# A change to a kernel

A Trainium2 kernel in raw Bass. Each change is traced through the code before it is run; then its result is given, and at the end why.

## The inputs

From the reference program:

~~~python
kernel_name = 'mk_macaron_d1_jaxref_r8_bf0d4b'
_drawn_inputs = setup_inputs
def setup_inputs(seed: int=0):
    np.random.seed(seed)
    _w = jnp.asarray
    def _L0_attn_setup():
        import jax, jax.numpy as jnp
        import numpy as np
        DIM = 128
        HEADS = 16
        HEAD_DIM = 64
        WINDOW = 64
        key = jax.random.key(seed)
        ks = jax.random.split(key, 9)
        s = lambda fan_in: 1.0 / np.sqrt(fan_in)
        x = jax.random.normal(ks[0], (2, 256, DIM), dtype=jnp.float32)
        W1 = jax.random.uniform(ks[1], (DIM, DIM), jnp.float32, -s(DIM), s(DIM))
        b1 = jax.random.uniform(ks[2], (DIM,), jnp.float32, -s(DIM), s(DIM))
        W2 = jax.random.uniform(ks[3], (DIM, DIM), jnp.float32, -s(DIM), s(DIM))
        b2 = jax.random.uniform(ks[4], (DIM,), jnp.float32, -s(DIM), s(DIM))
        Wg = jax.random.uniform(ks[5], (3 * HEADS * HEAD_DIM, DIM), jnp.float32, -s(DIM), s(DIM))
        bg = jax.random.uniform(ks[6], (3 * HEADS * HEAD_DIM,), jnp.float32, -s(DIM), s(DIM))
        Wo = jax.random.uniform(ks[7], (DIM, HEADS * HEAD_DIM), jnp.float32, -s(HEADS * HEAD_DIM), s(HEADS * HEAD_DIM))
        bo = jax.random.uniform(ks[8], (DIM,), jnp.float32, -s(HEADS * HEAD_DIM), s(HEADS * HEAD_DIM))
        return {'x': x, 'W1': W1, 'b1': b1, 'W2': W2, 'b2': b2, 'Wg': Wg, 'bg': bg, 'Wo': Wo, 'bo': bo}
    _L0_attn_in = _L0_attn_setup()
    def _L0_ffn_setup():
        import jax, jax.numpy as jnp
        import numpy as np
        DIM = 128
        HIDDEN = 384
        SCALE = 1.0 / 127.0
        def _dequant(w_int, dtype):
            return w_int.astype(dtype) * jnp.asarray(SCALE, dtype)
        key = jax.random.key(seed)
        k_x, k_g, k_u, k_d = jax.random.split(key, 4)
        x = jax.random.normal(k_x, (4, 256, DIM), dtype=jnp.float32)
        w_gate = jax.random.randint(k_g, (HIDDEN, DIM), -127, 128, dtype=jnp.int32)
        w_up = jax.random.randint(k_u, (HIDDEN, DIM), -127, 128, dtype=jnp.int32)
        w_down = jax.random.randint(k_d, (DIM, HIDDEN), -127, 128, dtype=jnp.int32)
        return {'x': x, 'w_gate': w_gate, 'w_up': w_up, 'w_down': w_down}
    _L0_ffn_in = _L0_ffn_setup()
    _d = {'L0_attn_x': _L0_attn_in['x'], 'L0_attn_W1': _L0_attn_in['W1'], 'L0_attn_b1': _L0_attn_in['b1'], 'L0_attn_W2': _L0_attn_in['W2'], 'L0_attn_b2': _L0_attn_in['b2'], 'L0_attn_Wg': _L0_attn_in['Wg'], 'L0_attn_bg': _L0_attn_in['bg'], 'L0_attn_Wo': _L0_attn_in['Wo'], 'L0_attn_bo': _L0_attn_in['bo'], 'L0_ffn_w_gate': _L0_ffn_in['w_gate'], 'L0_ffn_w_up': _L0_ffn_in['w_up'], 'L0_ffn_w_down': _L0_ffn_in['w_down']}
    _x0 = _d['L0_attn_x']
    _d['L0_attn_x'] = jax.random.normal(jax.random.fold_in(jax.random.key(seed), 1), (4, 1024, 128), dtype=_x0.dtype)
    del _x0
    return _d
def setup_inputs(seed=0):
    import zlib
    import numpy as np
    out = dict(_drawn_inputs(seed))
    spreads = {}
    factors = {'L0_attn_W1': 8.0,
     'L0_attn_b1': 8.0,
     'L0_attn_W2': 8.0,
     'L0_attn_b2': 8.0,
     'L0_attn_Wg': 8.0,
     'L0_attn_bg': 8.0,
     'L0_attn_Wo': 8.0,
     'L0_attn_bo': 8.0}
    for name, (base, spread) in spreads.items():
        noise = np.random.default_rng([zlib.crc32(name.encode()), seed]).standard_normal(out[name].shape)
        drawn = base * np.exp(spread * noise) if base else spread * noise
        out[name] = jnp.asarray(drawn.astype(out[name].dtype))
    for name, factor in factors.items():
        out[name] = (out[name] * factor).astype(out[name].dtype)
    return out
~~~

## The kernel

This version passes the check below. Parts that the changes do not touch are left out, as marked.

~~~python
from contextlib import ExitStack
import concourse.bass as bass
from concourse import mybir
F32 = mybir.dt.float32
F32R = mybir.dt.float32r
BF16 = mybir.dt.bfloat16
I32 = mybir.dt.int32
ALU = mybir.AluOpType
ACT = mybir.ActivationFunctionType
AX = mybir.AxisListType
P = 128
BANK = 512
MASKED = -3.0e38
EPS = 1e-5
class Tally:
    def __init__(self, sem, events, step=1):
        self.sem, self.events, self.step = sem, list(events), step
        self.per_pass = len(self.events) * step
    def after(self, event, turn):
        return (turn + 1) * self.per_pass + (self.events.index(event) + 1) * self.step
    def before(self, event, turn):
        return turn * self.per_pass + (self.events.index(event) + 1) * self.step
def macaron(nc, x, w1t, b1, w2t, b2, wqkvt, bqk, bv, wot, bo, wgatet, wupt, wdownt, out):
    TOK, D = x.shape
    BATCH, N = 4, TOK // 4
    DH, WINDOW = 64, 64
    PAIRS = wot.shape[0] // P
    TURNS = BATCH * PAIRS
    HID = wgatet.shape[1]
    HB = HID // P
    FS = 1.0 / 127.0
    CH = 512
    CHUNKS = TOK // CH
    CT = CH // P
    assert D == P and N == 1024 and CH == BANK
    STEPS = N // P
# ... lines 37 to 42 left out
    T_LAG, PV_LAG = 3, 5
    HEADS = "AB"
    SCORE = (0, 2)
    TRANSPOSED = (4, 5)
    ATTEND = 6
    MISC = 7
    ATTEND_AT = {5: 0, 7: 1, 1: 2, 3: 3}
    OUTPUTS = {6: "o0", 0: "o1", 2: "o2", 4: "o3"}
    JOBS = {1: "v0", 2: "k0", 3: "v1", 4: "k1", 5: "q0", 6: "q1"}
    FIRST = {"k0": 4, "k1": 5, "q0": 6, "q1": 3}
    JOB_ORDER = list(JOBS.values())
    T_BANK = {"ln1": 1, "ln2": 7}
    DOWN = 0
    WORK = 7
    hidden_keys = [(q * P + WINDOW, w) for q, w in zip(at_step, width)]
    EARLY = [lo >= BANK for lo, _ in hidden_keys]
    with ExitStack() as ctx:
        def sb(name, shape, dt=F32):
            return ctx.enter_context(nc.sbuf_tensor(name, shape, dt))
        def sem(name):
            return ctx.enter_context(nc.semaphore(name))
# ... lines 64 to 71 left out
        bo_row = sb("bo_row", [1, P])
        ones_row = sb("ones_row", [1, P])
        bo_all = sb("bo_all", [P, P])
        wo_sb = sb("wo_sb", [P, PAIRS, P])
# ... lines 76 to 78 left out
        h_sb = sb("h_sb", [P, TOK])
        probs = [sb(f"probs{c}", [P, 2, width[c]]) for c in range(STEPS)]
# ... lines 81 to 84 left out
        recips = sb("recips", [P, STEPS, 2])
        qt = [[sb(f"qt{r}{s}", [P, N], F32R) for s in range(2)] for r in range(2)]
        kt = [[sb(f"kt{r}{s}", [P, N], F32R) for s in range(2)] for r in range(2)]
        wq_sb = sb("wq_sb", [P, PAIRS * P])
        vs = [sb(f"vs{r}", [P, STEPS, P]) for r in range(2)]
        ends = {c: sb(f"ends{c}", [P, 2 * DH]) for c in range(STEPS) if shared[c]}
        vh = sb("vh", [P, STEPS - 1, P])
        attn = sb("attn", [P, STEPS // 2, 2 * P])
        hslot = [sb(f"hslot{r}", [P, N]) for r in range(2)]
        wslot = [sb(f"wslot{r}", [P, 3, P]) for r in range(2)]
        bslot = [sb(f"bslot{r}", [P, 2]) for r in range(2)]
        LNS = ["ln1", "ln2"]
        xn = {"ln1": [sb(f"xn_ln1{k}", [P, CT, D]) for k in range(2)], "ln2": [sb("xn_ln2", [P, CT, D])]}
# ... lines 98 to 100 left out
        veps = {ln: sb(f"veps_{ln}", [P, CT]) for ln in LNS}
        mhalf = sb("mhalf", [P, CT])
        xth = [sb(f"xth{k}", [P, 2, CH], F32R) for k in range(2)]
        gated = sb("gated", [P, HB, CH])
        hidden = [probst[k][:].rearrange("p t q -> p (t q)")[:, 0:HB * CH].rearrange("p (j n) -> p j n", j=HB) for k in range(2)]
        x2t = sb("x2t", [P, CH])
        y1 = sb("y1", [P, CH])
        iload = probs[1][:].rearrange("p h n -> p (h n)").bitcast(I32)
        bvx = vs[0]
        banks = ctx.enter_context(nc.psum_tensor("banks", [P, 8, BANK], F32))
        ints_loaded = sem("ints_loaded")
        x_loaded = [sem(f"x_loaded{k}") for k in range(3)]
        loaded = sem("loaded")
# ... lines 114 to 117 left out
        bq_scaled = sem("bq_scaled")
        bvx_ready = sem("bvx_ready")
        bo_done = sem("bo_done")
        stored = sem("stored")
        idle = sem("idle")
        table = sem("table")
        class Phase:
            pass
        def phase(name, lns):
            t = Phase()
            T = lambda n, ev, step=1: Tally(sem(f"{name}_{n}"), ev, step)
            t.stat = {ln: T(f"stat_{ln}", [f"{s}{k}" for s in "sa" for k in range(CT)]) for ln in lns}
            t.rstd = {ln: T(f"rstd_{ln}", ["e", "r"]) for ln in lns}
            t.norm = {ln: T(f"norm_{ln}", [f"n{k}" for k in range(CT)] if ln == "ln1" else ["n3"]) for ln in lns}
            t.tr = {ln: T(f"tr_{ln}", ["t"]) for ln in lns}
            t.copied = {ln: T(f"copied_{ln}", ["c"]) for ln in lns}
            t.xlo = T("xlo", ["l"])
            t.gu = T("gu", [f"g{j}" for j in range(HB)] + [f"u{j}" for j in range(HB)])
            t.silu = T("silu", [f"g{j}" for j in range(HB)])
            t.hid = T("hid", [f"h{j}" for j in range(HB)])
            t.down = T("down", ["d"])
            t.x1 = T("x1", ["x"])
            t.biased = T("biased", ["b"])
            t.m1 = T("m1", ["m"])
            t.y1 = T("y1", ["y"])
            t.m2 = T("m2", ["m"])
            t.h = T("h", ["h"])
            return t
        pa, pd = phase("a", LNS), phase("d", LNS[:1])
        T = lambda n, ev, step=1: Tally(sem(n), ev, step)
        by_head = [f"{c}{h}" for c in range(STEPS) for h in HEADS]
# ... lines 149 to 156 left out
        def taker(c, g):
            return int(g == 2) if c % 2 else g % 2
# ... lines 159 to 161 left out
        proj_qk = T("proj_qk", ["k0", "k1", "q0", "q1"])
# ... lines 163 to 166 left out
        wo_done = T("wo_done", ["o0", "o1", "o2", "o3"])
        wo_added = T("wo_added", ["o0", "o1", "o2", "o3"])
        halves = T("halves", HEADS, 16)
        slots = T("slots", ["h", "w", "q", "b"], 16)
        credits = {
            "sync": [slots, halves],
            "vector": [masked, maxed, inverted, taken[1], v_done, wo_added, qk_done],
            "scalar": [exped, taken[0], attn_out, qk_high],
            "tensor": [scored, turned, attended, proj_qk, proj_v, wo_done],
            "gpsimd": [normed],
        }
        for t in (pa, pd):
            credits["vector"] += [*t.stat.values(), t.xlo, t.hid, t.x1]
            credits["gpsimd"] += [*t.rstd.values(), t.norm["ln1"], t.biased]
            credits["tensor"] += [*t.tr.values(), t.gu, t.down, t.m1, t.m2]
            credits["scalar"] += [*t.copied.values(), t.silu, t.y1, t.h]
        credits["vector"] += [pa.norm["ln2"]]
        def done(eng, tally, event, t):
            if t >= 0:
                eng.wait_ge(tally.sem, tally.after(event, t))
        def chunk(t):
            return slice(t * CH, (t + 1) * CH)
        def give_credits(eng, name):
            for t in credits[name]:
                eng.sem_inc(t.sem, t.per_pass)
        def half(h):
            return slice(DH * h, DH * h + DH)
        def back(i, c, lag):
            return (i, c - lag) if c >= lag else (i - 1, c - lag + STEPS)
        def two_back(i, c):
            p = c // 2
            return (p - 2, i) if p >= 2 else (p + 2, i - 1)
        def last_pair(i, p):
            return (p - 1, i) if p else (STEPS // 2 - 1, i - 1)
        def job_turn(job, i):
            return i + 1 if job[0] in "kq" else i - 1 if job in ("o1", "o2", "o3") else i
        def runs(job, carry, more):
            return more if job[0] in "kq" else carry or job not in ("o1", "o2", "o3")
        block = ctx.enter_context(nc.Block())
        @block.sync
        def _(sp):
# ... lines 208 to 210 left out
            x_parts = [slice(0, CT), slice(CT, 2 * CT), slice(2 * CT, TOK // P)]
            sp.dma_start(resident[:, x_parts[0], :], x_src[:, x_parts[0], :]).then_inc(x_loaded[0], 16)
            for dst, src in ((iload[:, 0:HID], wgatet), (iload[:, HID:2 * HID], wupt),
                             (iload[:, 2 * HID:3 * HID].rearrange("p (j n) -> p j n", j=HB), wdownt.rearrange("(j p) n -> p j n", p=P))):
                sp.dma_start(dst, src).then_inc(ints_loaded, 16)
            for k in (1, 2):
                sp.dma_start(resident[:, x_parts[k], :], x_src[:, x_parts[k], :]).then_inc(x_loaded[k], 16)
            for dst, src in (
                (w1_sb[:], w1t), (w2_sb[:], w2t), (b1_sb[:], b1), (b2_sb[:], b2),
                (bqk_sb[:], bqk.rearrange("p (g t) -> p g t", t=2)), (bv_sb[:], bv),
                (wo_sb[:], wot.rearrange("(g p) n -> p g n", p=P)), (bo_row[:], bo), (wq_sb[:], wqkvt[:, 0:PAIRS * P]),
            ):
                sp.dma_start(dst, src).then_inc(loaded, 16)
            w_src = wqkvt.rearrange("p (t g n) -> p t g n", t=3, n=P)
            def load_slots(n, r):
                h_at = sp.snap((n // PAIRS) * N) if not isinstance(n, int) else 0
                g_at = sp.snap(n % PAIRS) if not isinstance(n, int) else n
                if not isinstance(n, int):
                    sp.wait_ge(proj_v.sem, proj_v.after("v1", n - 2))
                    sp.wait_ge(qk_done.sem, qk_done.after("q1", n - 2))
                if not (isinstance(n, int) and n == 0):
                    sp.wait_ge(slots.sem, slots.after("b", n - 1))
                sp.dma_start(hslot[r][:], h_sb[:, bass.ds(h_at, N)]).then_inc(slots.sem, 16)
                sp.dma_start(wslot[r][:, 1:3, :].unsqueeze(2), w_src[:, 1:3, bass.ds(g_at, 1), :]).then_inc(slots.sem, 16)
                sp.dma_start(wslot[r][:, 0:1, :], wq_sb[:].rearrange("p (g n) -> p g n", n=P)[:, bass.ds(g_at, 1), :]).then_inc(slots.sem, 16)
                sp.dma_start(bslot[r][:].unsqueeze(1), bqk_sb[:, bass.ds(g_at, 1), :]).then_inc(slots.sem, 16)
            sp.wait_ge(bq_scaled, 2)
            sp.wait_ge(pa.h.sem, pa.h.after("h", N // CH - 1))
            load_slots(0, 0)
            load_slots(1, 1)
            def value_halves(n, r):
                sp.wait_ge(v_done.sem, v_done.after("v1", n))
                sp.wait_ge(attended.sem, attended.after(STEPS // 2 - 1, n - 1))
                for h in range(2):
                    sp.dma_start(vh[half(h), :, half(h)], vs[r][0:DH, 1:STEPS, half(h)]).then_inc(halves.sem, 16)
            sp.wait_ge(zeroed, 1)
            sp.wait_ge(pa.h.sem, pa.h.after("h", CHUNKS - 1))
            with sp.Fori(0, TURNS // 2 - 1) as i:
                for r in range(2):
                    value_halves(i * 2 + r, r)
                    load_slots(i * 2 + 2 + r, r)
            for r in range(2):
                value_halves(TURNS - 2 + r, r)
            out_dst = out.rearrange("(k p) d -> p k d", p=P)
            with sp.Fori(0, CHUNKS) as t:
                at = sp.snap(t * CT)
                sp.wait_ge(pd.x1.sem, pd.x1.after("x", t))
                sp.dma_start(out_dst[:, bass.ds(at, CT), :], resident[:, bass.ds(at, CT), :]).then_inc(stored, 16)
            sp.wait_ge(stored, 16 * CHUNKS)
        @block.gpsimd
        def _(pool):
# ... lines 262 to 271 left out
            def rstd_of(ph, ln, t):
                done(pool, ph.stat[ln], f"a{CT - 1}", t)
                done(pool, ph.norm[ln], "n3", t - 3)
                pool.sem_inc(idle, 1)
                nc.gpsimd.tensor_scalar(veps[ln][:], mv[ln][t % 3][:, :, 1], EPS, None, ALU.add).then_inc(ph.rstd[ln].sem, 1)
                done(pool, ph.rstd[ln], "e", t)
                nc.gpsimd.tensor_tensor(rstd[ln][t % 3][:], veps[ln][:], mhalf[:], ALU.pow).then_inc(ph.rstd[ln].sem, 1)
            def layernorm(ph, t):
                done(pool, ph.rstd["ln1"], "r", t)
                done(pool, ph.tr["ln1"], "t", t - 2)
                pool.sem_inc(idle, 1)
                for k in range(CT):
                    nc.gpsimd.tensor_scalar(xn["ln1"][t % 2][:, k, :], xres[:, t * CH + k * D:t * CH + (k + 1) * D], mv["ln1"][t % 3][:, k, 0:1],
                                            rstd["ln1"][t % 3][:, k:k + 1], ALU.subtract, ALU.mult).then_inc(ph.norm["ln1"].sem, 1)
            def add_bias(t):
                if t == 0:
                    pool.wait_ge(bo_done, 2)
                done(pool, pa.norm["ln2"], "n3", t)
                here = xres[:, chunk(t)].rearrange("p (k d) -> p k d", d=D)
                nc.gpsimd.tensor_tensor(here, here, bo_all[:].unsqueeze(1).to_broadcast([P, CT, P]), ALU.add).then_inc(pa.biased.sem, 1)
            def feed_forward(ph):
                for t in range(3):
                    rstd_of(ph, "ln1", t)
                    if t < 2:
                        layernorm(ph, t)
                if ph is pa:
                    nc.gpsimd.memset(vh[:], 0.0).then_inc(zeroed, 1)
                for t in range(CHUNKS + 2):
                    if ph is pa and 0 <= t - 2 < CHUNKS:
                        rstd_of(pa, "ln2", t - 2)
                    if t + 2 < CHUNKS:
                        layernorm(ph, t + 2)
                    if ph is pa and 0 <= t - 2 < CHUNKS:
                        add_bias(t - 2)
                    if t + 3 < CHUNKS:
                        rstd_of(ph, "ln1", t + 3)
            feed_forward(pa)
            def normalise(c, i):
                pool.wait_ge(inverted.sem, inverted.after(c, i))
                pool.sem_inc(idle, 1)
                for h in range(2):
                    here = probs[c][:, h, 0:fulls[c] * P]
                    last = nc.gpsimd.tensor_scalar(here, here, recips[:, c, h:h + 1], None, ALU.mult)
                    if shared[c]:
                        last = nc.gpsimd.tensor_scalar(ends[c][:, half(h)], probs[c][:, h, fulls[c] * P:width[c]], recips[:, c, h:h + 1], None, ALU.mult)
                    last.then_inc(normed.sem, 1)
# ... lines 318 to 322 left out
        def _(act):
            give_credits(act, "scalar")
            def queries_keys(name, n, r, bank=MISC):
                kind, j = name[0], int(name[1])
                act.wait_ge(proj_qk.sem, proj_qk.after(name, n))
                nc.scalar.activation((qt if kind == "q" else kt)[r][0][:, j * BANK:(j + 1) * BANK], banks[:, bank, :], ACT.Identity,
                                     bias=bslot[r][:, 0:1] if kind == "q" else bslot[r][:, 1:2]).then_inc(qk_high.sem, 1)
            def copy_transposed(ph, ln, t):
                done(act, ph.tr[ln], "t", t)
                if ln == "ln1":
                    done(act, ph.gu, f"u{HB - 1}", t - 2)
                    nc.scalar.activation(xth[t % 2][:, 0, :], banks[:, T_BANK[ln], :], ACT.Copy).then_inc(ph.copied[ln].sem, 1)
                else:
                    done(act, ph.m1, "m", t - 1)
                    nc.scalar.activation(x2t[:], banks[:, T_BANK[ln], :], ACT.Copy).then_inc(ph.copied[ln].sem, 1)
            def silus(ph, t):
                for j in range(HB):
                    done(act, ph.gu, f"g{j}", t)
                    done(act, ph.hid, f"h{j}", t - 1)
                    nc.scalar.activation(gated[:, j, :], banks[:, 1 + j, :], ACT.Silu, scale=FS).then_inc(ph.silu.sem, 1)
            def inner(t):
                done(act, pa.m1, "m", t)
                done(act, pa.m2, "m", t - 1)
                nc.scalar.activation(y1[:], banks[:, T_BANK["ln2"], :], ACT.Silu, bias=b1_sb[:]).then_inc(pa.y1.sem, 1)
            def hidden_state(t):
                done(act, pa.m2, "m", t)
                nc.scalar.activation(h_sb[:, chunk(t)], banks[:, T_BANK["ln2"], :], ACT.Identity, bias=b2_sb[:]).then_inc(pa.h.sem, 1)
            def feed_forward(ph):
                if ph is pa:
                    copy_transposed(ph, "ln1", 0)
                for t in range(CHUNKS + 3):
                    if t < CHUNKS:
                        silus(ph, t)
                    if ph is pa and t == 0:
                        act.wait_ge(bo_done, 1)
                        nc.scalar.activation(bo_all[:], banks[:, WORK, 0:P], ACT.Copy).then_inc(bo_done, 1)
                    if ph is pa and 0 <= t - 3 < CHUNKS:
                        hidden_state(t - 3)
                    if t + 1 < CHUNKS:
                        copy_transposed(ph, "ln1", t + 1)
                    if ph is pa and 0 <= t - 2 < CHUNKS:
                        if t - 2 == CHUNKS - 1:
                            queries_keys("q0", 0, 0, FIRST["q0"])
                        copy_transposed(pa, "ln2", t - 2)
                        if t - 2 == CHUNKS - 2:
                            queries_keys("k0", 0, 0, FIRST["k0"])
                        if t - 2 == CHUNKS - 1:
                            queries_keys("q1", 0, 0, FIRST["q1"])
                        inner(t - 2)
                        if t - 2 == CHUNKS - 2:
                            queries_keys("k1", 0, 0, FIRST["k1"])
                        if t - 2 == CHUNKS - 1:
                            act.wait_ge(pa.y1.sem, pa.y1.after("y", t - 2))
                            nc.scalar.activation(spare[:], b1_sb[:], ACT.Exp, scale=0.0).then_inc(table, 1)
            feed_forward(pa)
            def exps(c, i):
                act.wait_ge(turned.sem, turned.after((c, groups[c] - 1), i - 1))
                for h in range(2):
                    act.wait_ge(maxed.sem, maxed.after(f"{c}{HEADS[h]}", i))
                    src = banks[:, SCORE[h]:SCORE[h] + 2, :].rearrange("p b n -> p (b n)")[:, 0:width[c]]
                    nc.scalar.activation(probs[c][:, h, :], src, ACT.Exp, bias=negmax[:, c, h:h + 1],
                                         accum_out=sums[:, c, h:h + 1]).then_inc(exped.sem, 1)
            def take(c, g, i):
                act.wait_ge(turned.sem, turned.after((c, g), i))
                act.wait_ge(attended.sem, attended.after(*two_back(i, c)))
                w = min(4, turns_in[c] - 4 * g)
                nc.scalar.activation(probst[c // 2 % 2][:, 4 * g:4 * g + w, c % 2 * P:(c % 2 + 1) * P],
                                     banks[:, TRANSPOSED[g % 2], 0:w * P].rearrange("p (t q) -> p t q", q=P), ACT.Copy).then_inc(taken[0].sem, 1)
            def attention_out(p, i):
                act.wait_ge(attended.sem, attended.after(p, i))
                act.wait_ge(wo_done.sem, wo_done.after(f"o{p}", i - 1))
                nc.scalar.activation(attn[:, p, :], banks[:, ATTEND, 0:2 * P], ACT.Copy).then_inc(attn_out.sem, 1)
            def step(c, i, r, carry=True, more=True):
                ti, tc = back(i, c, T_LAG)
                turning = carry or c >= T_LAG
                mine = [g for g in range(groups[tc]) if turning and taker(tc, g) == 0]
                for g in mine:
                    if g < 2:
                        take(tc, g, ti)
                exps(c, i)
                if c in ATTEND_AT and (carry or c >= PV_LAG):
                    for g in mine:
                        if g >= 2:
                            take(tc, g, ti)
                    attention_out(ATTEND_AT[c], i if c >= PV_LAG else i - 1)
                job = JOBS.get(c, "none")
                if job[0] in "kq" and runs(job, carry, more):
                    queries_keys(job, job_turn(job, i), 1 - r if job_turn(job, 0) else r)
                if c not in ATTEND_AT or not (carry or c >= PV_LAG):
                    for g in mine:
                        if g >= 2:
                            take(tc, g, ti)
            for c in range(STEPS):
                step(c, 0, 0, carry=False)
            with act.Fori(0, TURNS // 2 - 1) as i2:
                for c in range(STEPS):
                    step(c, i2 * 2 + 1, 1)
# ... lines 420 to 434 left out
        def _(dve):
# ... lines 436 to 439 left out
            def statistics(ph, ln, t):
                done(dve, ph.norm[ln], "n3", t - 3)
                if ln == "ln2":
                    done(dve, ph.x1, "x", t)
                for k in range(CT):
                    nc.vector.bn_stats(stats[ln][t % 2][:, k, :], xres[:, t * CH + k * D:t * CH + (k + 1) * D]).then_inc(ph.stat[ln].sem, 1)
                done(dve, ph.stat[ln], f"s{CT - 1}", t)
                for k in range(CT):
                    nc.vector.bn_aggr(mv[ln][t % 3][:, k, :], stats[ln][t % 2][:, k, :]).then_inc(ph.stat[ln].sem, 1)
            def layernorm2(t):
                done(dve, pa.tr["ln2"], "t", t - 1)
                done(dve, pa.rstd["ln2"], "r", t)
                for k in range(CT):
                    last = nc.vector.tensor_scalar(xn["ln2"][0][:, k, :], xres[:, t * CH + k * D:t * CH + (k + 1) * D], mv["ln2"][t % 3][:, k, 0:1],
                                                   rstd["ln2"][t % 3][:, k:k + 1], ALU.subtract, ALU.mult)
                last.then_inc(pa.norm["ln2"].sem, 1)
            def low(ph, t):
                done(dve, ph.copied["ln1"], "c", t)
                done(dve, ph.gu, f"u{HB - 1}", t - 2)
                nc.vector.tensor_tensor(xth[t % 2][:, 1, :], banks[:, T_BANK["ln1"], :], xth[t % 2][:, 0, :], ALU.subtract).then_inc(ph.xlo.sem, 1)
            def gate(ph, t):
                for j in range(HB):
                    done(dve, ph.silu, f"g{j}", t)
                    done(dve, ph.gu, f"u{j}", t)
                    done(dve, ph.down, "d", t - 2)
                    nc.vector.tensor_tensor(hidden[t % 2][:, j, :], gated[:, j, :], banks[:, 1 + HB + j, :], ALU.mult).then_inc(ph.hid.sem, 1)
            def residual(ph, t):
                done(dve, ph.down, "d", t)
                here = xres[:, chunk(t)]
                nc.vector.scalar_tensor_tensor(out=here, in0=banks[:, DOWN, :], scalar=0.5 * FS * FS, in1=here,
                                               op0=ALU.mult, op1=ALU.add).then_inc(ph.x1.sem, 1)
            def queries_keys_low(name, n, r, bank=MISC):
                kind, j = name[0], int(name[1])
                dve.wait_ge(qk_high.sem, qk_high.after(name, n))
                high, low = (t[:, j * BANK:(j + 1) * BANK] for t in (qt if kind == "q" else kt)[r])
                nc.vector.scalar_tensor_tensor(out=low, in0=banks[:, bank, :], scalar=bslot[r][:, 0:1] if kind == "q" else bslot[r][:, 1:2],
                                               in1=high, op0=ALU.add, op1=ALU.subtract).then_inc(qk_done.sem, 1)
            def feed_forward(ph):
                if ph is pa:
                    for t in range(3):
                        dve.wait_ge(x_loaded[t], 16)
                        statistics(ph, "ln1", t)
                        if t == 0:
                            dve.wait_ge(ints_loaded, 16 * 3)
                            nc.vector.tensor_copy(wff[:], iload[:, 0:2 * HID].rearrange("p (j n) -> p j n", n=P)).then_inc(weights_ready, 1)
                            nc.vector.tensor_copy(wdn[:], iload[:, 2 * HID:3 * HID].rearrange("p (j n) -> p j n", n=P)).then_inc(weights_ready, 1)
                if ph is pa:
                    low(ph, 0)
                    dve.wait_ge(loaded, 16 * 9)
                    for g in range(PAIRS):
                        nc.vector.tensor_scalar(bvx[:, g, :], bvx[:, g, :], bv_sb[:, g:g + 1], None, ALU.mult).then_inc(bvx_ready, 1)
                    nc.vector.tensor_scalar(bqk_sb[:, :, 0], bqk_sb[:, :, 0], DH ** -0.5, None, ALU.mult).then_inc(bq_scaled, 1)
                    nc.vector.tensor_scalar(wq_sb[:], wq_sb[:], DH ** -0.5, None, ALU.mult).then_inc(bq_scaled, 1)
                for t in range(CHUNKS + 2):
                    if t < CHUNKS:
                        gate(ph, t)
                    if ph is pa and 0 <= t - 2 < CHUNKS:
                        layernorm2(t - 2)
                    if t + 1 < CHUNKS:
                        low(ph, t + 1)
                    if t + 3 < CHUNKS:
                        statistics(ph, "ln1", t + 3)
                    if 0 <= t - 1 < CHUNKS:
                        residual(ph, t - 1)
                        if ph is pa:
                            statistics(pa, "ln2", t - 1)
                        if ph is pa and t == CHUNKS:
                            queries_keys_low("k0", 0, 0, FIRST["k0"])
                            queries_keys_low("k1", 0, 0, FIRST["k1"])
            feed_forward(pa)
            def row_max(c, i):
# ... lines 511 to 513 left out
                for heads in ([slice(0, 2)] if lo < BANK < hi else [slice(0, 1), slice(1, 2)]):
                    here = rows[:, heads, lo:hi]
                    hidden = mask[:, 0:hi - lo].unsqueeze(1).to_broadcast([P, here.shape[1], hi - lo])
                    last = nc.vector.tensor_tensor(here, here, hidden, ALU.add)
                last.then_inc(masked.sem, 1)
                dve.wait_ge(masked.sem, masked.after(c, i))
                for h in range(2):
                    dve.wait_ge(scored.sem, scored.after(f"{c}{HEADS[h]}", i))
                    nc.vector.tensor_reduce(negmax[:, c, h:h + 1], rows[:, h, 0:hi], AX.X, ALU.max, negate=True).then_inc(maxed.sem, 1)
            def invert(c, i):
                dve.wait_ge(exped.sem, exped.after(f"{c}B", i))
                nc.vector.reciprocal(recips[:, c, :], sums[:, c, :]).then_inc(inverted.sem, 1)
            def take(c, g, i):
                dve.wait_ge(turned.sem, turned.after((c, g), i))
                dve.wait_ge(attended.sem, attended.after(*two_back(i, c)))
                w = min(4, turns_in[c] - 4 * g)
                nc.vector.tensor_copy(probst[c // 2 % 2][:, 4 * g:4 * g + w, c % 2 * P:(c % 2 + 1) * P],
                                      banks[:, TRANSPOSED[g % 2], 0:w * P].rearrange("p (t q) -> p t q", q=P)).then_inc(taken[1].sem, 1)
            def values(name, n, r):
                j = int(name[1])
                dve.wait_ge(proj_v.sem, proj_v.after(name, n))
                nc.vector.tensor_copy(vs[r][:, 4 * j:4 * j + 4, :].rearrange("p m d -> p (m d)"), banks[:, MISC, :]).then_inc(v_done.sem, 1)
# ... lines 536 to 544 left out
            def evict(job, i, r, carry, more):
# ... lines 546 to 553 left out
                else:
                    queries_keys_low(job, job_turn(job, i), 1 - r if job_turn(job, 0) else r)
            def step(c, i, r, carry=True, more=True):
                ti, tc = back(i, c, T_LAG)
                turning = carry or c >= T_LAG
                row_max(c, i)
                for g in range(groups[tc]):
                    if turning and taker(tc, g) == 1:
                        take(tc, g, ti)
                job = JOBS.get(c, "none")
                if job[0] == "v":
                    evict(job, i, r, carry, more)
                invert(c, i)
                if c in OUTPUTS:
                    evict(OUTPUTS[c], i, r, carry, more)
                if job[0] in "kq":
                    evict(job, i, r, carry, more)
            queries_keys_low("q0", 0, 0, FIRST["q0"])
            queries_keys_low("q1", 0, 0, FIRST["q1"])
            for c in range(STEPS):
                step(c, 0, 0, carry=False)
            with dve.Fori(0, TURNS // 2 - 1) as i2:
                for c in range(STEPS):
                    step(c, i2 * 2 + 1, 1)
# ... lines 578 to 595 left out
        def _(pe):
# ... lines 597 to 610 left out
            def gate_up(ph, t):
                done(pe, ph.xlo, "l", t)
                for j in range(2 * HB):
                    if j < HB:
                        done(pe, ph.silu, f"g{j}", t - 1)
                    else:
                        done(pe, ph.hid, f"h{j - HB}", t - 1)
                    if ph is pd and t == 0 and 1 + j == ATTEND:
                        pe.wait_ge(wo_added.sem, wo_added.after("o3", TURNS - 1))
                    mm(banks[:, 1 + j, :], wff[:, j, :], xth[t % 2][:, 0, :], start=True, stop=False)
                    mm(banks[:, 1 + j, :], wff[:, j, :], xth[t % 2][:, 1, :], start=False, stop=True).then_inc(ph.gu.sem, 1)
            def down(ph, t):
                done(pe, ph.hid, f"h{HB - 1}", t)
                done(pe, ph.x1, "x", t - 1)
                for k in range(CT):
# ... lines 626 to 628 left out
                    if k == 1 and ph is pa and 0 <= t - 1 < CHUNKS:
                        transposed(pa, "ln2", t - 1)
                last.then_inc(ph.down.sem, 1)
            def inner(t):
                done(pe, pa.copied["ln2"], "c", t)
                mm(banks[:, T_BANK["ln2"], :], w1_sb[:], x2t[:], start=True, stop=True).then_inc(pa.m1.sem, 1)
            def outer(t):
                done(pe, pa.y1, "y", t)
                mm(banks[:, T_BANK["ln2"], :], w2_sb[:], y1[:], start=True, stop=True).then_inc(pa.m2.sem, 1)
            def project(name, n, r, bank=MISC):
                kind, j = name[0], int(name[1])
                if name == "k0":
                    pe.wait_ge(slots.sem, slots.after("b", n))
                w = wslot[r][:, "qkv".index(kind), :]
                bank = banks[:, bank, :]
                if kind != "v":
                    last = mm(bank, w, hslot[r][:, j * BANK:(j + 1) * BANK], start=True, stop=True)
                else:
                    for m in range(4):
                        toks = slice((4 * j + m) * P, (4 * j + m + 1) * P)
                        last = mm(bank[:, m * P:(m + 1) * P], hslot[r][:, toks], w, start=True, stop=True)
                last.then_inc((proj_v if kind == "v" else proj_qk).sem, 1)
            def feed_forward(ph):
                if ph is pa:
                    transposed(ph, "ln1", 0)
                    pe.wait_ge(weights_ready, 2)
                for t in range(CHUNKS + 3):
                    if t < CHUNKS:
                        gate_up(ph, t)
                    if ph is pa and t == 0:
                        pe.wait_ge(loaded, 16 * 9)
                        pe.wait_ge(consts, 2)
                        pe.wait_ge(bvx_ready, PAIRS)
                        for g in range(PAIRS):
                            mm(banks[:, WORK, 0:P], bvx[:, g, :], wo_sb[:, g, :], start=(g == 0), stop=False)
                        mm(banks[:, WORK, 0:P], ones_row[:], bo_row[:], start=False, stop=True).then_inc(bo_done, 1)
                    if ph is pa and t == 2:
                        pe.wait_ge(bo_done, 2)
                    if ph is pa and 0 <= t - 3 < CHUNKS:
                        outer(t - 3)
                    if t + 1 < CHUNKS:
                        transposed(ph, "ln1", t + 1)
                    if 0 <= t - 1 < CHUNKS:
                        down(ph, t - 1)
                        if ph is pa and t == CHUNKS:
                            project("k0", 0, 0, FIRST["k0"])
                    elif ph is pa and 0 <= t - 2 < CHUNKS:
                        project("q0", 0, 0, FIRST["q0"])
                        transposed(pa, "ln2", t - 2)
                        project("q1", 0, 0, FIRST["q1"])
                    if ph is pa and 0 <= t - 2 < CHUNKS:
                        inner(t - 2)
                    if ph is pa and t == CHUNKS:
                        project("k1", 0, 0, FIRST["k1"])
            pe.wait_ge(gp_const, 5)
            feed_forward(pa)
            def misc_read(job, n):
                if job[0] in "kq":
                    pe.wait_ge(qk_done.sem, qk_done.after(job, n))
                else:
                    pe.wait_ge(v_done.sem, v_done.after(job, n))
# ... lines 690 to 755 left out
            def turns_of(c, i, gs):
                for g in gs:
                    if g < groups[c]:
                        turn(c, g, i)
            def step(c, i, r, carry=True, more=True):
                ti, tc = back(i, c, T_LAG)
                turning = carry or c >= T_LAG
                attending = c in ATTEND_AT and (carry or c >= PV_LAG)
                score(c, i, r)
                if turning:
                    turns_of(tc, ti, (0, 1))
                job = JOBS.get(c, "none")
                if c in JOBS and runs(job, carry, more):
                    k = JOB_ORDER.index(job)
                    earlier = [name for name in JOB_ORDER[:k] if runs(name, carry, more)]
                    name, t = (earlier[-1], i) if earlier else (JOB_ORDER[-1], i - 1)
                    misc_read(name, job_turn(name, t))
                    if not carry and k == 0:
                        done(pe, pa.h, "h", CHUNKS - 1)
                    project(job, job_turn(job, i), 1 - r if job_turn(job, 0) else r)
                if turning and attending:
                    turns_of(tc, ti, (2, 3))
                if attending:
                    attend(ATTEND_AT[c], *((i, r) if c >= PV_LAG else (i - 1, 1 - r)))
                if c in OUTPUTS and runs(OUTPUTS[c], carry, more):
                    output(OUTPUTS[c], job_turn(OUTPUTS[c], i))
                if turning and not attending:
                    turns_of(tc, ti, (2, 3))
# ... lines 784 to 804 left out
def kernel(L0_attn_x, L0_attn_W1, L0_attn_b1, L0_attn_W2, L0_attn_b2, L0_attn_Wg, L0_attn_bg, L0_attn_Wo, L0_attn_bo,
# ... lines 806 to 822 left out
    for name, a in arrays.items():
        feed[f"in_{name}"] = np.ascontiguousarray(a)
        args.append(nc.dram_tensor(f"in_{name}", a.shape, mybir.dt.from_np(a.dtype), kind="ExternalInput").ap())
    out = nc.dram_tensor("y", arrays["x"].shape, F32, kind="ExternalOutput").ap()
# ... lines 827 to 830 left out
~~~

## The check

Each version is built for the chip and then run in the instruction-level simulator with its race detector on. The run must end, and the outputs must be finite and agree with the reference within bounds. A version can fail by a data race, a semaphore race, a deadlock, NaN or inf, wrong values, a read of memory that it has not written, or a refusal by the build. The simulator fills memory that was never written with NaN and refuses most reads of bytes that still belong to an earlier tile. The race detector takes semaphore waits and drains, with what follows from them, as order. Queue order serves between TensorE's matmuls and transposes, except in the row-tile case below; on another engine it does not order a compute instruction's write after an earlier compute instruction's read, whatever the distance. It also counts as data races, when nothing orders them, two engines on one PSUM bank and 32-partition quadrant, reads included; two matmuls from different row tiles of one tiling mode into one bank and quadrant; and two Pool instructions in which different Q7 cores both read or both write the same 16 partitions, the cores being counted from each operand's start partition. A wait on an engine's compute instruction covers its earlier compute instructions. Most reads of SBUF or PSUM bytes last written under another tensor's name are refused, padding included.

## Change 1, to the kernel above

~~~diff
--- before.py
+++ after.py
@@ -85,13 +85,14 @@
         recips = sb("recips", [P, STEPS, 2])
         qt = [[sb(f"qt{r}{s}", [P, N], F32R) for s in range(2)] for r in range(2)]
         kt = [[sb(f"kt{r}{s}", [P, N], F32R) for s in range(2)] for r in range(2)]
-        wq_sb = sb("wq_sb", [P, PAIRS * P])
+        wq_sb = probs[3][:].rearrange("p h n -> p (h n)")[:, 0:PAIRS * P]
+        wsplit = sb("wsplit", [P, 2, 2, P], F32R)
         vs = [sb(f"vs{r}", [P, STEPS, P]) for r in range(2)]
         ends = {c: sb(f"ends{c}", [P, 2 * DH]) for c in range(STEPS) if shared[c]}
         vh = sb("vh", [P, STEPS - 1, P])
         attn = sb("attn", [P, STEPS // 2, 2 * P])
         hslot = [sb(f"hslot{r}", [P, N]) for r in range(2)]
-        wslot = [sb(f"wslot{r}", [P, 3, P]) for r in range(2)]
+        wslot = [sb("wslot0", [P, 3, P]), sb("wslot1", [P, 1, P])]
         bslot = [sb(f"bslot{r}", [P, 2]) for r in range(2)]
         LNS = ["ln1", "ln2"]
         xn = {"ln1": [sb(f"xn_ln1{k}", [P, CT, D]) for k in range(2)], "ln2": [sb("xn_ln2", [P, CT, D])]}
@@ -101,6 +102,12 @@
         veps = {ln: sb(f"veps_{ln}", [P, CT]) for ln in LNS}
         mhalf = sb("mhalf", [P, CT])
         xth = [sb(f"xth{k}", [P, 2, CH], F32R) for k in range(2)]
+        hsplit = [xth[k][:].rearrange("p a n -> p (a n)") for k in range(2)]
+        wk_raw = vs[1][:].rearrange("p k d -> p (k d)")
+        w_parts = (kt[1], kt[0])
+        h_parts = qt[1]
+        h_dram = nc.dram_tensor("h_split", [P, 2, TOK], F32, kind="Internal").ap()
+        w_dram = nc.dram_tensor("w_split", [P, 2, 2, PAIRS * P], F32, kind="Internal").ap()
         gated = sb("gated", [P, HB, CH])
         hidden = [probst[k][:].rearrange("p t q -> p (t q)")[:, 0:HB * CH].rearrange("p (j n) -> p j n", j=HB) for k in range(2)]
         x2t = sb("x2t", [P, CH])
@@ -121,6 +128,11 @@
         stored = sem("stored")
         idle = sem("idle")
         table = sem("table")
+        w_high = sem("w_high")
+        w_low = sem("w_low")
+        w_stored = sem("w_stored")
+        h_stored = [sem(f"h_stored{k}") for k in range(2)]
+        first_slot = sem("first_slot")
         class Phase:
             pass
         def phase(name, lns):
@@ -142,6 +154,8 @@
             t.y1 = T("y1", ["y"])
             t.m2 = T("m2", ["m"])
             t.h = T("h", ["h"])
+            t.h_high = T("h_high", ["h"])
+            t.h_low = T("h_low", ["h"])
             return t
         pa, pd = phase("a", LNS), phase("d", LNS[:1])
         T = lambda n, ev, step=1: Tally(sem(n), ev, step)
@@ -167,19 +181,20 @@
         wo_done = T("wo_done", ["o0", "o1", "o2", "o3"])
         wo_added = T("wo_added", ["o0", "o1", "o2", "o3"])
         halves = T("halves", HEADS, 16)
-        slots = T("slots", ["h", "w", "q", "b"], 16)
+        slots = T("slots", ["h", "w", "b"], 16)
+        parts = T("parts", ["h0", "h1", "w"], 16)
         credits = {
-            "sync": [slots, halves],
+            "sync": [slots, parts, halves],
             "vector": [masked, maxed, inverted, taken[1], v_done, wo_added, qk_done],
             "scalar": [exped, taken[0], attn_out, qk_high],
             "tensor": [scored, turned, attended, proj_qk, proj_v, wo_done],
             "gpsimd": [normed],
         }
         for t in (pa, pd):
-            credits["vector"] += [*t.stat.values(), t.xlo, t.hid, t.x1]
+            credits["vector"] += [*t.stat.values(), t.xlo, t.hid, t.x1, t.h_low]
             credits["gpsimd"] += [*t.rstd.values(), t.norm["ln1"], t.biased]
             credits["tensor"] += [*t.tr.values(), t.gu, t.down, t.m1, t.m2]
-            credits["scalar"] += [*t.copied.values(), t.silu, t.y1, t.h]
+            credits["scalar"] += [*t.copied.values(), t.silu, t.y1, t.h, t.h_high]
         credits["vector"] += [pa.norm["ln2"]]
         def done(eng, tally, event, t):
             if t >= 0:
@@ -218,7 +233,7 @@
             for dst, src in (
                 (w1_sb[:], w1t), (w2_sb[:], w2t), (b1_sb[:], b1), (b2_sb[:], b2),
                 (bqk_sb[:], bqk.rearrange("p (g t) -> p g t", t=2)), (bv_sb[:], bv),
-                (wo_sb[:], wot.rearrange("(g p) n -> p g n", p=P)), (bo_row[:], bo), (wq_sb[:], wqkvt[:, 0:PAIRS * P]),
+                (wo_sb[:], wot.rearrange("(g p) n -> p g n", p=P)), (bo_row[:], bo), (wq_sb, wqkvt[:, 0:PAIRS * P]), (wk_raw, wqkvt[:, PAIRS * P:2 * PAIRS * P]),
             ):
                 sp.dma_start(dst, src).then_inc(loaded, 16)
             w_src = wqkvt.rearrange("p (t g n) -> p t g n", t=3, n=P)
@@ -231,13 +246,44 @@
                 if not (isinstance(n, int) and n == 0):
                     sp.wait_ge(slots.sem, slots.after("b", n - 1))
                 sp.dma_start(hslot[r][:], h_sb[:, bass.ds(h_at, N)]).then_inc(slots.sem, 16)
-                sp.dma_start(wslot[r][:, 1:3, :].unsqueeze(2), w_src[:, 1:3, bass.ds(g_at, 1), :]).then_inc(slots.sem, 16)
-                sp.dma_start(wslot[r][:, 0:1, :], wq_sb[:].rearrange("p (g n) -> p g n", n=P)[:, bass.ds(g_at, 1), :]).then_inc(slots.sem, 16)
+                sp.dma_start(wslot[r][:, 2 - 2 * r, :].unsqueeze(1), w_src[:, 2, bass.ds(g_at, 1), :]).then_inc(slots.sem, 16)
                 sp.dma_start(bslot[r][:].unsqueeze(1), bqk_sb[:, bass.ds(g_at, 1), :]).then_inc(slots.sem, 16)
+            def store_rows(t):
+                sp.wait_ge(pa.h_low.sem, pa.h_low.after("h", t))
+                for k in range(2):
+                    sp.dma_start(h_dram[:, k, chunk(t)], h_parts[k][:, t % 2 * CH:(t % 2 + 1) * CH].bitcast(F32)).then_inc(h_stored[t % 2], 16)
+            def load_parts(n):
+                h_at = sp.snap((n // PAIRS) * N) if not isinstance(n, int) else 0
+                g_at = sp.snap((n % PAIRS) * P) if not isinstance(n, int) else n * P
+                if not isinstance(n, int):
+                    sp.wait_ge(proj_qk.sem, proj_qk.after("q1", n - 1))
+                    sp.wait_ge(parts.sem, parts.after("w", n - 1))
+                for k in range(2):
+                    sp.dma_start(hsplit[k].bitcast(F32), h_dram[:, k, bass.ds(h_at, N)]).then_inc(parts.sem, 16)
+                sp.dma_start(wsplit[:].bitcast(F32), w_dram[:, :, :, bass.ds(g_at, P)]).then_inc(parts.sem, 16)
             sp.wait_ge(bq_scaled, 2)
+            for j, src in enumerate((wq_sb, wk_raw)):
+                sp.dma_start(wslot[0][:, j, :], src[:, 0:P]).then_inc(first_slot, 16)
+            for j in range(2):
+                sp.wait_ge(w_low, j + 1)
+                for k in range(2):
+                    sp.dma_start(w_dram[:, j, k, :], w_parts[j][k][:].bitcast(F32)).then_inc(w_stored, 16)
+            store_rows(0)
+            store_rows(1)
             sp.wait_ge(pa.h.sem, pa.h.after("h", N // CH - 1))
             load_slots(0, 0)
             load_slots(1, 1)
+            for t in range(2, CHUNKS - 2):
+                store_rows(t)
+            sp.wait_ge(pa.gu.sem, pa.gu.after(f"u{HB - 1}", CHUNKS - 1))
+            sp.wait_ge(w_stored, 16 * 4)
+            for k in range(2):
+                sp.wait_ge(h_stored[k], 16 * (CHUNKS - 2))
+            load_parts(1)
+            for t in range(CHUNKS - 2, CHUNKS):
+                store_rows(t)
+            for k in range(2):
+                sp.wait_ge(h_stored[k], 16 * CHUNKS)
             def value_halves(n, r):
                 sp.wait_ge(v_done.sem, v_done.after("v1", n))
                 sp.wait_ge(attended.sem, attended.after(STEPS // 2 - 1, n - 1))
@@ -249,6 +295,7 @@
                 for r in range(2):
                     value_halves(i * 2 + r, r)
                     load_slots(i * 2 + 2 + r, r)
+                    load_parts(i * 2 + 2 + r)
             for r in range(2):
                 value_halves(TURNS - 2 + r, r)
             out_dst = out.rearrange("(k p) d -> p k d", p=P)
@@ -347,6 +394,15 @@
             def hidden_state(t):
                 done(act, pa.m2, "m", t)
                 nc.scalar.activation(h_sb[:, chunk(t)], banks[:, T_BANK["ln2"], :], ACT.Identity, bias=b2_sb[:]).then_inc(pa.h.sem, 1)
+                act.wait_ge(pa.h.sem, pa.h.after("h", t))
+                if t >= 2:
+                    act.wait_ge(h_stored[t % 2], 16 * 2 * (t // 2))
+                nc.scalar.activation(h_parts[0][:, t % 2 * CH:(t % 2 + 1) * CH], h_sb[:, chunk(t)], ACT.Copy).then_inc(pa.h_high.sem, 1)
+            def weight_parts():
+                act.wait_ge(bq_scaled, 2)
+                act.wait_ge(loaded, 16 * 10)
+                for j, src in enumerate((wq_sb, wk_raw)):
+                    nc.scalar.activation(w_parts[j][0][:], src, ACT.Copy).then_inc(w_high, 1)
             def feed_forward(ph):
                 if ph is pa:
                     copy_transposed(ph, "ln1", 0)
@@ -356,6 +412,8 @@
                     if ph is pa and t == 0:
                         act.wait_ge(bo_done, 1)
                         nc.scalar.activation(bo_all[:], banks[:, WORK, 0:P], ACT.Copy).then_inc(bo_done, 1)
+                    if ph is pa and t == 1:
+                        weight_parts()
                     if ph is pa and 0 <= t - 3 < CHUNKS:
                         hidden_state(t - 3)
                     if t + 1 < CHUNKS:
@@ -365,6 +423,7 @@
                             queries_keys("q0", 0, 0, FIRST["q0"])
                         copy_transposed(pa, "ln2", t - 2)
                         if t - 2 == CHUNKS - 2:
+                            act.wait_ge(w_stored, 16 * 4)
                             queries_keys("k0", 0, 0, FIRST["k0"])
                         if t - 2 == CHUNKS - 1:
                             queries_keys("q1", 0, 0, FIRST["q1"])
@@ -413,6 +472,9 @@
                         if g >= 2:
                             take(tc, g, ti)
             for c in range(STEPS):
+                if c == 1:
+                    for k in range(2):
+                        act.wait_ge(h_stored[k], 16 * CHUNKS)
                 step(c, 0, 0, carry=False)
             with act.Fori(0, TURNS // 2 - 1) as i2:
                 for c in range(STEPS):
@@ -468,6 +530,16 @@
                 here = xres[:, chunk(t)]
                 nc.vector.scalar_tensor_tensor(out=here, in0=banks[:, DOWN, :], scalar=0.5 * FS * FS, in1=here,
                                                op0=ALU.mult, op1=ALU.add).then_inc(ph.x1.sem, 1)
+            def weight_rests():
+                for j, src in enumerate((wq_sb, wk_raw)):
+                    dve.wait_ge(w_high, j + 1)
+                    nc.vector.tensor_tensor(w_parts[j][1][:], src, w_parts[j][0][:], ALU.subtract).then_inc(w_low, 1)
+            def row_rests(t):
+                done(dve, pa.h_high, "h", t)
+                if t >= 2:
+                    dve.wait_ge(h_stored[t % 2], 16 * 2 * (t // 2))
+                cols = slice(t % 2 * CH, (t % 2 + 1) * CH)
+                nc.vector.tensor_tensor(h_parts[1][:, cols], h_sb[:, chunk(t)], h_parts[0][:, cols], ALU.subtract).then_inc(pa.h_low.sem, 1)
             def queries_keys_low(name, n, r, bank=MISC):
                 kind, j = name[0], int(name[1])
                 dve.wait_ge(qk_high.sem, qk_high.after(name, n))
@@ -485,11 +557,11 @@
                             nc.vector.tensor_copy(wdn[:], iload[:, 2 * HID:3 * HID].rearrange("p (j n) -> p j n", n=P)).then_inc(weights_ready, 1)
                 if ph is pa:
                     low(ph, 0)
-                    dve.wait_ge(loaded, 16 * 9)
+                    dve.wait_ge(loaded, 16 * 10)
                     for g in range(PAIRS):
                         nc.vector.tensor_scalar(bvx[:, g, :], bvx[:, g, :], bv_sb[:, g:g + 1], None, ALU.mult).then_inc(bvx_ready, 1)
                     nc.vector.tensor_scalar(bqk_sb[:, :, 0], bqk_sb[:, :, 0], DH ** -0.5, None, ALU.mult).then_inc(bq_scaled, 1)
-                    nc.vector.tensor_scalar(wq_sb[:], wq_sb[:], DH ** -0.5, None, ALU.mult).then_inc(bq_scaled, 1)
+                    nc.vector.tensor_scalar(wq_sb, wq_sb, DH ** -0.5, None, ALU.mult).then_inc(bq_scaled, 1)
                 for t in range(CHUNKS + 2):
                     if t < CHUNKS:
                         gate(ph, t)
@@ -503,6 +575,10 @@
                         residual(ph, t - 1)
                         if ph is pa:
                             statistics(pa, "ln2", t - 1)
+                        if ph is pa and t == 2:
+                            weight_rests()
+                        if ph is pa and 3 <= t <= CHUNKS:
+                            row_rests(t - 3)
                         if ph is pa and t == CHUNKS:
                             queries_keys_low("k0", 0, 0, FIRST["k0"])
                             queries_keys_low("k1", 0, 0, FIRST["k1"])
@@ -571,6 +647,9 @@
             queries_keys_low("q0", 0, 0, FIRST["q0"])
             queries_keys_low("q1", 0, 0, FIRST["q1"])
             for c in range(STEPS):
+                if c == 1:
+                    for t in range(CHUNKS - 2, CHUNKS):
+                        row_rests(t)
                 step(c, 0, 0, carry=False)
             with dve.Fori(0, TURNS // 2 - 1) as i2:
                 for c in range(STEPS):
@@ -637,16 +716,25 @@
                 mm(banks[:, T_BANK["ln2"], :], w2_sb[:], y1[:], start=True, stop=True).then_inc(pa.m2.sem, 1)
             def project(name, n, r, bank=MISC):
                 kind, j = name[0], int(name[1])
+                whole = isinstance(n, int) and n == 0
                 if name == "k0":
+                    if whole:
+                        pe.wait_ge(slots.sem, slots.after("b", n))
+                        pe.wait_ge(first_slot, 16 * 2)
+                    else:
+                        pe.wait_ge(parts.sem, parts.after("w", n))
+                if name == "v0":
                     pe.wait_ge(slots.sem, slots.after("b", n))
-                w = wslot[r][:, "qkv".index(kind), :]
                 bank = banks[:, bank, :]
-                if kind != "v":
-                    last = mm(bank, w, hslot[r][:, j * BANK:(j + 1) * BANK], start=True, stop=True)
-                else:
+                if kind == "v":
                     for m in range(4):
                         toks = slice((4 * j + m) * P, (4 * j + m + 1) * P)
-                        last = mm(bank[:, m * P:(m + 1) * P], hslot[r][:, toks], w, start=True, stop=True)
+                        last = mm(bank[:, m * P:(m + 1) * P], hslot[r][:, toks], wslot[r][:, 2 - 2 * r, :], start=True, stop=True)
+                elif whole:
+                    last = mm(bank, wslot[0][:, "qk".index(kind), :], hslot[r][:, j * BANK:(j + 1) * BANK], start=True, stop=True)
+                else:
+                    for t, (sw, sh) in enumerate(((0, 0), (0, 1), (1, 0))):
+                        last = mm(bank, wsplit[:, "qk".index(kind), sw, :], hsplit[sh][:, j * BANK:(j + 1) * BANK], start=t == 0, stop=t == 2)
                 last.then_inc((proj_v if kind == "v" else proj_qk).sem, 1)
             def feed_forward(ph):
                 if ph is pa:
@@ -656,7 +744,7 @@
                     if t < CHUNKS:
                         gate_up(ph, t)
                     if ph is pa and t == 0:
-                        pe.wait_ge(loaded, 16 * 9)
+                        pe.wait_ge(loaded, 16 * 10)
                         pe.wait_ge(consts, 2)
                         pe.wait_ge(bvx_ready, PAIRS)
                         for g in range(PAIRS):
~~~

### Trace

1. Hunks in order.
- `wq_sb` becomes a view of `probs[3]`; new `wsplit` [P,2,2,P]; `wslot1` shrinks to [P,1,P].
- Views: `hsplit` over `xth`, `wk_raw` over `vs[1]`, `w_parts = (kt[1], kt[0])`, `h_parts = qt[1]`; DRAM `h_dram`, `w_dram`.
- Semaphores `w_high`, `w_low`, `w_stored`, `h_stored[k]`, `first_slot`; tallies `h_high`, `h_low`, `parts`; `slots` drops to three events; credits extended.
- Sync: a tenth load on `loaded`; `load_slots` loads only the v weight; `store_rows`, `load_parts`, `first_slot` loads, weight stores.
- Scalar: `hidden_state` writes `h_parts[0]`; `weight_parts`; waits on `w_stored` and `h_stored`.
- Vector: `weight_rests`, `row_rests`, `loaded` at 160.
- Tensor: `project` waits, three-matmul split; `loaded` at 160.

2. Constants. TOK 4096, N 1024, PAIRS 8, TURNS 32, CHUNKS 8, STEPS 8. `loaded` has ten DMAs, all three waits ask 160. `slots.per_pass` is 48, `after("b", n)` = 48(n+1)+48; `parts` likewise. `probs[3]` needs 2·width[3] ≥ 1024; `width` is in omitted lines. `output`, `add_output`, `attend`, `score`, `turn`, `transposed` and the phase-d entries are left out.

3. Weight split. Scalar waits `bq_scaled` 2 before reading `wq_sb`; vector waits `w_high` j+1; sync waits `w_low` j+1. The high part was written before `w_high`, so the chain covers both stores. Who overwrites the sources? `exps(3, 0)` writes `probs[3]` and `values("v0", 1, 1)` writes `vs[1]`. Their earlier readers are the `first_slot` DMAs, scalar and vector. Tensor waits `first_slot` 32 at `project("k0", 0)`; scalar's `queries_keys("k0")` waits `proj_qk` after that, and `act.wait_ge(w_stored, 64)` covers both `w_low` increments. Vector inherits both through `qk_high`. `kt[0]` and `kt[1]` are overwritten only behind the same `w_stored` wait. Closed.

4. Row split counts. Each `store_rows(t)` adds 32 to `h_stored[t % 2]`. For t=2 the wait is 32 (chunk 0), t=5 waits 64 (chunks 1, 3), t=7 waits 96. No later store on that parity is issued until the waiter itself has produced chunk t, so the count means only the intended DMAs. Sync waits 96 on each parity after chunks 0 to 5 (three each, 16·6 = 96), and 128 after all eight. Scalar's wait for 128 at c=1 precedes its write of `qt[1]` for turn 1; vector's low write follows through `qk_high`.

5. Deadlock in the prologue? `load_slots(0, 0)` now sits behind `store_rows(1)`, which needs `row_rests(1)` at vector t=4, which needs `hidden_state(1)` at scalar t=4. Tensor needs the slots only at t=8. `row_rests(5)` at vector t=8 needs scalar t=8's `hidden_state(5)`, `outer(5)`, and store 3, all before `k0`. `hidden_state(6)` at scalar t=9 waits store 4, from vector t=7; `hidden_state(7)` waits store 5, from vector t=8. `row_rests(6)` and `(7)` come after vector step 0, which needs scalar's `exps(0)` only, placed before the c=1 wait. Sync runs `load_parts(1)` and stores 6, 7 without needing later vector work. No cycle.

6. `xth` reused as `hsplit`. `load_parts(1)` writes both tensors after `pa.gu.after("u2", 7)`: all tensor reads of `xth` are covered. Vector's `low(pa, 7)` precedes `gate_up(7)` through `xlo`. The return to phase d: scalar's `copy_transposed(pd, "ln1", 0)` writes `xth[0]` after tensor's last split read at turn 31's q1, issued in turn 30; scalar waited on `proj_qk` for that job. Closed.

7. `parts` counts. Credit 48; `load_parts(1)` brings 96. Tensor's first split projection is `project("k0", 1, 1)`, waiting `parts.after("w", 1)` = 2·48+48 = 144. There is no `load_parts(0)`. So after credit and `load_parts(1)` the value is 96, which equals `after("w", 0)`. Is 144 reached? The next increments come from `load_parts(2)`.

8. `load_parts(2)` in loop trip i=0, r=0. It waits `proj_qk.after("q1", 1)`, the q1 projection for turn 1, and `parts.after("w", 1)` = 144. The second wait is on a semaphore that only sync's own `load_parts` DMAs raise. Value at that point: `give_credits` adds `per_pass` once, 48, and three DMAs of 16 add 48, total 96. Compare with `slots`: credit 48, `load_slots(0, 0)` brings 96 = `after("b", 0)`, which `load_slots(1, 1)` waits for, and then 144 = `after("b", 1)`. That tally is consistent because turn 0 is loaded. `parts` lacks a turn-0 pass, and no printed line adds a second credit: `parts` appears once in `credits["sync"]`, and the diff has no extra `sem_inc`. The sync engine's `give_credits` call is in omitted lines 208 to 210, which the diff does not alter, and the function gives exactly `t.per_pass` per listed tally.

9. Following it through. Tensor, turn 0 (`carry=False`, `more=True`): step c=1 runs `v0` with `slots.after("b", 0)` = 96, met. Step c=2 has job `k0`; `job_turn("k0", 0)` = 1, r = 1 − 0 = 1. `whole` is false since n = 1, so `pe.wait_ge(parts.sem, parts.after("w", 1))` asks for 144. `after` gives (1+1)·48 + (2+1)·16 = 96+48 = 144. The semaphore holds 96. Sync, meanwhile, enters the loop at `value_halves(0, 0)`, waiting `v_done.after("v1", 0)`; `v1` is projected at tensor step c=3, behind the blocked c=2. Even past that, `load_parts(2)` would wait for tensor's q1 of turn 1 and for 144 itself. Nothing else increments `parts`. Tensor waits on sync, sync waits on tensor.

10. Do earlier faults intervene? Before that point, `slots` in `project("v0")` and `k0` whole match step 8's counts. `bslot[1]` reads for turn 1 lost the `slots.after("b", 1)` wait at `k0`; but sync issues `load_slots(1, 1)` without awaiting it before `load_parts(1)`, so scalar's `queries_keys("k0", 1, 1)` would read `bslot[1]` with no printed ordering. That read lies behind `proj_qk` for k0 of turn 1, which never fires, so it is not reached.

11. Legality. The new DMAs bitcast both SBUF sides to F32, so no cast is asked of the SP queue; the Trainium skill, "DMA: Bandwidth & Descriptors", ties casts and float32r destinations to GpSimd. Whether the build accepts DMA-written bytes as float32r matmul operands, the Trainium skill does not say. `wsplit` is a 4-D copy with 128-element contiguous runs. SBUF shrinks: −4096 (`wq_sb`) +2048 −1024 bytes per partition. The DMAs into `iload`-style views keep the owner's name: `probs3`, `vs1`, `xth`. The vector subtracts have both inputs at partition 0. The three matmuls into one bank start with `start=True` at t=0.

12. Weighing. The certain fault is the `parts` count, one pass short on every schedule: tensor stops at `project("k0", 1, 1)` needing 144 with 96 available, and sync cannot issue more. The `bslot[1]` race lies behind the stall. A refusal over float32r operands is possible and would come first, but no printed line shows it. The forecast is a deadlock in turn 0, step c=2.

Verdict before the run: it deadlocks (chance of passing: 3 in 100).

### Result

The version deadlocked.

~~~text
DeadlockException: Deadlock detected!
simulate(): machine quiescent with 39 timeline(s) still parked — deadlock:
  core 0 I-2033: parked on SemWait { wait: SyncWait { sync_type: semaphore, id: 175, ant_name: Some("qk_high"), wait_mode: sem_ge_imm, wait_value: Some(9), wait_reg: None }, receive_overhead_ns: 7 }
  core 0 I-3496: parked on SemWait { wait: SyncWait { sync_type: semaphore, id: 182, ant_name: Some("parts"), wait_mode: sem_ge_imm, wait_value: Some(144), wait_reg: None }, receive_overhead_ns: 29 }
[cut]
~~~

## Trying a fix

Steps 7 to 9 hold: `parts` stops at 96 where tensor asks for 144, and `qk_high` 9 is the dependent `k0` wait; further lines are cut. `parts` starts at turn 1, so both waits need one turn less. `k0` must also regain its `slots` wait, guarding step 10's `bslot[1]`.

~~~diff
--- before.py
+++ after.py
@@ -258,5 +258,5 @@
                 if not isinstance(n, int):
                     sp.wait_ge(proj_qk.sem, proj_qk.after("q1", n - 1))
-                    sp.wait_ge(parts.sem, parts.after("w", n - 1))
+                    sp.wait_ge(parts.sem, parts.after("w", n - 2))
                 for k in range(2):
                     sp.dma_start(hsplit[k].bitcast(F32), h_dram[:, k, bass.ds(h_at, N)]).then_inc(parts.sem, 16)
@@ -719,9 +719,9 @@
                 whole = isinstance(n, int) and n == 0
                 if name == "k0":
+                    pe.wait_ge(slots.sem, slots.after("b", n))
                     if whole:
-                        pe.wait_ge(slots.sem, slots.after("b", n))
                         pe.wait_ge(first_slot, 16 * 2)
                     else:
-                        pe.wait_ge(parts.sem, parts.after("w", n))
+                        pe.wait_ge(parts.sem, parts.after("w", n - 1))
                 if name == "v0":
                     pe.wait_ge(slots.sem, slots.after("b", n))
~~~

Turn 1 now waits for 96, which `load_parts(1)` reaches, and each later turn adds 48. `load_parts(n)` still follows the previous `q1`, so the next increments come after tensor's wait. The restored `slots` wait is met by the preceding `load_slots(n)` and reaches the bias reads through `proj_qk`. The risk is a second fault behind the stall: an unordered reuse of `xth`, `probs[3]` or `vs[1]` in left-out lines, or the accuracy of the three-term product. Chance of passing: 82 in 100.

The patched version passed the check.

The run confirms the two shifted `parts` turns together; neither was run alone, and nothing was run on a chip. They cure the stall and keep the split. By the Trainium skill's DMA rules the restored `slots` wait is redundant: "`k0` must also regain" it is false, since the full `parts` count already covers the earlier `bslot` DMA.

## Why change 1 failed

The rule comes from the code. `Tally.after(event, turn)` counts one credit and a pass for every turn from 0, so a tally whose first pass belongs to turn 1 has to be read one turn lower by all its waiters, or be given one more pass of credit. Before the change, `k0` waited on `slots`, whose turn-0 pass `load_slots(0, 0)` supplies.

A chip would hang too (not run): the Trainium skill, "Debugging Trainium Hangs", lists unsatisfiable semaphore waits as a cause.

The trace in hindsight. Steps 7 to 9 decided it. The float32r doubt of steps 11 and 12 is settled for the build, which accepted the kernel.

The `bslot[1]` race of steps 10 and 12 does not hold. `load_slots(n, r)` is issued before `load_parts(n)` on the same queue. Each tally's DMAs cover 128 partitions, so all 16 DMA engines carry them, and each engine's increment lands after its earlier writes (the Trainium skill, "DMA: Bandwidth & Descriptors"). Tensor's full `parts` count at `k0` therefore covers the `bslot` load as well. The patched version adds a `slots` wait there, so its run does not test this.

Resting on left-out lines: step 8's single sync credit, step 6's return to phase d, step 5's vector step 0, step 2's `width`.

To carry over. When a change adds a turn-indexed semaphore tally whose producer skips the first turn, add up, for each wait, the credit and the increments that can be issued before it is met, and compare the sum with the formula's value there, the producer's own wait included.
